# A change to a kernel

A Trainium2 kernel in Tile for eight cores. Each change is traced through the code before it is run; then its result is given, and at the end why.

## The inputs

From the reference program:

~~~python
kernel_name = 'mk_prb_d1_jaxref_r4_4d471f'
_drawn_inputs = setup_float32
def setup_float32(seed: int=0):
    np.random.seed(seed)
    _w = jnp.asarray
    def _L0_attn_setup():
        import jax, jax.numpy as jnp
        import numpy as np
        B, T, D, N, R = (2, 512, 256, 16, 64)
        key = jax.random.key(0)
        ks = jax.random.split(key, 8)
        sc = 0.02
        return {'x': jax.random.normal(ks[0], (B, T, D), jnp.float32), 'W_in': jax.random.normal(ks[1], (2 * D, D), jnp.float32) * sc, 'conv_w': jax.random.normal(ks[2], (D, 3), jnp.float32) * sc, 'W_x': jax.random.normal(ks[3], (R + 2 * N, D), jnp.float32) * sc, 'W_dt': jax.random.normal(ks[4], (D, R), jnp.float32) * sc, 'b_dt': jnp.ones((D,), jnp.float32), 'A_log': jnp.full((D, N), -2.0, jnp.float32), 'D_param': jnp.ones((D,), jnp.float32), 'W_C': jax.random.normal(ks[5], (D, N), jnp.float32) * sc, 'W_out': jax.random.normal(ks[6], (D, D), jnp.float32) * sc}
    _L0_attn_in = _L0_attn_setup()
    def _L0_ffn_setup():
        import jax, jax.numpy as jnp
        import numpy as np
        B, C, D = (2, 512, 256)
        I = 512
        E, K = (8, 2)
        CF = 1.25
        key = jax.random.key(0)
        k1, k2, k3, k4 = jax.random.split(key, 4)
        scale = 0.02
        return {'hidden_states': jax.random.normal(k1, (B, C, D), jnp.float32), 'Wg': jax.random.normal(k2, (E, D), jnp.float32) * scale, 'W1': jax.random.normal(k3, (E, D, 2 * I), jnp.float32) * scale, 'W2': jax.random.normal(k4, (E, I, D), jnp.float32) * scale}
    _L0_ffn_in = _L0_ffn_setup()
    _d = {'L0_attn_x': _L0_attn_in['x'], 'L0_attn_W_in': _L0_attn_in['W_in'], 'L0_attn_conv_w': _L0_attn_in['conv_w'], 'L0_attn_W_x': _L0_attn_in['W_x'], 'L0_attn_W_dt': _L0_attn_in['W_dt'], 'L0_attn_b_dt': _L0_attn_in['b_dt'], 'L0_attn_A_log': _L0_attn_in['A_log'], 'L0_attn_D_param': _L0_attn_in['D_param'], 'L0_attn_W_C': _L0_attn_in['W_C'], 'L0_attn_W_out': _L0_attn_in['W_out'], 'L0_ffn_Wg': _L0_ffn_in['Wg'], 'L0_ffn_W1': _L0_ffn_in['W1'], 'L0_ffn_W2': _L0_ffn_in['W2']}
    _x0 = _d['L0_attn_x']
    _d['L0_attn_x'] = jax.random.normal(jax.random.fold_in(jax.random.key(0), 1), (1, 4096, 256), dtype=_x0.dtype)
    del _x0
    return _d
def setup_float32(seed=0):
    import zlib
    import numpy as np
    out = dict(_drawn_inputs(seed))
    spreads = {'L0_attn_b_dt': (1.0, 0.6), 'L0_attn_A_log': (-2.0, 0.6), 'L0_attn_D_param': (1.0, 0.6)}
    factors = {'L0_attn_W_in': 8.0,
     'L0_attn_conv_w': 8.0,
     'L0_attn_W_x': 8.0,
     'L0_attn_W_C': 8.0,
     'L0_attn_W_out': 8.0,
     'L0_ffn_Wg': 29.056,
     'L0_ffn_W1': 25.376,
     'L0_ffn_W2': 25.32}
    for name, (base, spread) in spreads.items():
        noise = np.random.default_rng([zlib.crc32(name.encode()), seed]).standard_normal(out[name].shape)
        drawn = base * np.exp(spread * noise) if base else spread * noise
        out[name] = jnp.asarray(drawn.astype(out[name].dtype))
    for name, factor in factors.items():
        out[name] = (out[name] * factor).astype(out[name].dtype)
    return out
def setup_inputs():
    return {k: jnp.asarray(v).astype(jnp.bfloat16) for k, v in setup_float32(0).items()}
~~~

## The kernel

This version passes the check below.

~~~python
import math
from contextlib import ExitStack
import numpy as np
import ml_dtypes
import concourse.bass as bass
import concourse.tile as tile
from concourse import mybir
from concourse.expressions import smax, smin
AF = mybir.ActivationFunctionType
ALU = mybir.AluOpType
AX = mybir.AxisListType
BF = mybir.dt.bfloat16
I32 = mybir.dt.int32
F16 = mybir.dt.float16
U32 = mybir.dt.uint32
F32 = mybir.dt.float32
G8 = [list(range(8))]
T, D, E, CAP = 4096, 256, 8, 1280
NK = 4
CHK = T // NK
LN_EPS = 1e-5
DT_EPS = 1e-5
NCH = 5
def input_shard_spec():
    return {}
def _tables(nc):
    bf = ml_dtypes.bfloat16
    ident = np.eye(128, dtype=np.float32)
    upper = np.triu(np.ones((128, 128), np.float32), 1)
    sel = np.zeros((128, 2, 32), np.float32)
    for p in range(128):
        for h in range(2):
            sel[p, h, h * 16 + p // 8] = 1.0
    ramp = np.tile(np.arange(128, dtype=np.float32), (128, 1))
    cst = np.concatenate([ident, upper, sel.reshape(128, 64), ramp], axis=1)
    percore = np.zeros((8, 8, 2), np.float32)
    for c in range(8):
        for p in range(8):
            side, k = divmod(p, 4)
            gone = (side == 0 and k == 0 and c == 0) or (side == 1 and k == 3 and c == 7)
            percore[c, p, 0] = 0.0 if gone else 1.0
            percore[c, p, 1] = 1.0 if p < c else 0.0
    own = np.zeros((8, 128, NK), np.float32)
    for c in range(8):
        for k in range(NK):
            own[c, :, k] = c * 512 + k * 128 + np.arange(128) - 2048
    return (nc.inline_tensor(cst.astype(bf), name="cst_tab"),
            nc.inline_tensor(own, name="own_tab"),
            nc.inline_tensor(percore, name="percore_tab"))
def kernel(tc, ins, outs):
    nc = tc.nc
    out = outs[0]
    x = ins["L0_attn_x"]
    cst_d, own_d, pc_d = _tables(nc)
    V, S, PE, PL = nc.vector, nc.scalar, nc.tensor, nc.gpsimd
    groups = [(0, 1), (1, 4)]
    du_d = [nc.dram_tensor(f"du_d{i}", [16, 4, b - a, 8, 128], BF) for i, (a, b) in enumerate(groups)]
    x_d = nc.dram_tensor("x_d", [8, NK, 128, D], BF)
    y_d = nc.dram_tensor("y_d", [NCH, 8, 2, 128, D], BF)
    b_d = [nc.dram_tensor(f"b_d{i}", [16, b - a, 8, 128], BF) for i, (a, b) in enumerate(groups)]
    pid = nc.sync.partition_id()
    with ExitStack() as st:
        st.enter_context(tc.manual_schedule())
        cp = st.enter_context(tc.tile_pool(name="const", bufs=1))
        wk = st.enter_context(tc.tile_pool(name="work", bufs=2))
        ps = st.enter_context(tc.tile_pool(name="ps", bufs=2, space=bass.MemoryType.PSUM))
        ph = st.enter_context(tc.tile_pool(name="ph", bufs=1, space=bass.MemoryType.PSUM))
        pacc = st.enter_context(tc.tile_pool(name="pacc", bufs=1, space=bass.MemoryType.PSUM))
        def pst(shape, dt, name):
            return ps.tile(shape, dt, name=name, tag="ps")
        ab = [0]
        def pht(shape, dt, name):
            ab[0] ^= 1
            return ph.tile(shape, dt, name=name, tag=f"ph{ab[0]}")
        warm = cp.tile([128, 512], BF, name="warm")
        V.memset(warm[:], 0.0)
        S.preload_act_table_set("natural_log_exp_and_others")
        x2 = x[0]
        xt = cp.tile([128, NK, D], BF, name="xt")
        xr = x2.rearrange("(k r) d -> r k d", k=NK)
        nc.sync.dma_start(xt[:], xr[bass.ds(pid * 128, 128)])
        win = cp.tile([128, 4, D], BF, name="win")
        S.dma_start(win[:], ins["L0_attn_W_in"][:, :].rearrange("(a p) d -> p a d", p=128))
        cst = cp.tile([128, 448], BF, name="cst")
        PL.dma_start(cst[:], cst_d[:, :])
        ident = cst[:, 0:128]
        upper = cst[:, 128:256]
        sel = cst[:, 256:320].rearrange("p (h m) -> p h m", h=2)
        ramp = cst[:, 320:448]
        cw = cp.tile([128, 2, 3], BF, name="cw")
        S.dma_start(cw[:], ins["L0_attn_conv_w"][:, :].rearrange("(a p) d -> p a d", p=128))
        hal = cp.tile([8, D], BF, name="hal")
        pc = cp.tile([8, 2], F32, name="pc")
        nc.sync.dma_start(pc[:], pc_d[bass.ds(pid, 1)].rearrange("o p c -> (o p) c"))
        nc.sync.dma_start(hal[0:1], x2[bass.ds(smax(pid * 128 - 1, 0), 1)])
        nc.sync.dma_start(hal[1:4], x2[bass.ds(pid * 128 + CHK - 1, 2 * CHK + 1)][0:2 * CHK + 1:CHK])
        nc.sync.dma_start(hal[4:7], x2[bass.ds(pid * 128 + 128, 2 * CHK + 1)][0:2 * CHK + 1:CHK])
        nc.sync.dma_start(hal[7:8], x2[bass.ds(smin(pid * 128 + 128 + 3 * CHK, T - 1), 1)])
        own = cp.tile([128, NK], F32, name="own")
        wx = cp.tile([96, D], BF, name="wx")
        S.dma_start(wx[:], ins["L0_attn_W_x"][:, :])
        wg = cp.tile([8, D], BF, name="wg")
        nc.sync.dma_start(wg[:], ins["L0_ffn_Wg"][:, :])
        wdt = cp.tile([128, 2, 64], BF, name="wdt")
        PL.dma_start(wdt[:], ins["L0_attn_W_dt"][:, :].rearrange("(a p) d -> p a d", p=128))
        bdt = cp.tile([1, D], BF, name="bdt")
        PL.dma_start(bdt[:], ins["L0_attn_b_dt"][:][None])
        wc = cp.tile([128, 2, 128], BF, name="wc")
        PL.memset(wc[:], 0.0)
        PL.dma_start(wc[:, :, 96:112], ins["L0_attn_W_C"][:, :].rearrange("(a p) d -> p a d", p=128))
        alog = cp.tile([128, 2, 2], BF, name="alog")
        for h in range(2):
            for nh in range(2):
                nc.sync.dma_start(alog[:, h, nh:nh + 1],
                                  ins["L0_attn_A_log"][bass.ds(pid * 16 + h * 128, 16), nh * 8:nh * 8 + 8][:, :, None])
        dpr = cp.tile([128, 2], BF, name="dpr")
        PL.dma_start(dpr[:], ins["L0_attn_D_param"][:].rearrange("(a p) -> p a", p=128))
        wout = cp.tile([128, 2, D], BF, name="wout")
        PL.dma_start(wout[:], ins["L0_attn_W_out"][:, :].rearrange("(a p) d -> p a d", p=128))
        nc.sync.dma_start(own[:], own_d[bass.ds(pid, 1)].rearrange("o p c -> (o p) c"))
        w1 = cp.tile([128, 2, 1024], BF, name="w1")
        w2 = cp.tile([128, 4, D], BF, name="w2")
        nc.sync.dma_start(w1[:], ins["L0_ffn_W1"][bass.ds(pid, 1)].rearrange("o (k p) f -> p (o k) f", p=128))
        ones = cp.tile([128, 512], BF, name="ones")
        PL.memset(ones[:], 1.0)
        cbias = cp.tile([128, 1], F32, name="cbias")
        V.memset(cbias[:], LN_EPS)
        mv = cp.tile([128, NK + 1, 2], F32, name="mv")
        V.memset(mv[:, 0], 1.0)
        wxT = cp.tile([128, 2, 112], BF, name="wxT")
        V.memset(wxT[:], 0.0)
        cwf = cp.tile([128, 2, 3], F32, name="cwf")
        V.tensor_copy(cwf[:], cw[:])
        dg = cp.tile([128, 2, 3, 128], BF, name="dg")
        for a in range(2):
            for j in range(3):
                V.tensor_scalar(dg[:, a, j], ident, cwf[:, a, j:j + 1], None, op0=ALU.mult)
        def transposes(src_views):
            pt = pst([128, 8, 128], BF, "pt")
            for q, v in enumerate(src_views):
                PE.transpose(pt[:, q], v, ident)
            return pt
        def spin(n):
            dum = pst([128, 512], F32, "dum")
            for _ in range(n):
                PE.matmul(dum[:], warm[:, 0:128], warm[:], start=True, stop=True)
        spin(8)
        wcT = cp.tile([128, 2, 2, 3, 128], BF, name="wcT")
        pws = []
        for dk in range(2):
            pw = pht([128, 2, 512], F32, "pw")
            for a in range(2):
                PE.matmul(pw[:, a, 0:384], win[:, a, dk * 128:dk * 128 + 128], dg[:, a].rearrange("p j e -> p (j e)"), start=True, stop=True)
            pws.append(pw)
        S.copy(wcT[:, 0].rearrange("p a j e -> p a (j e)"), pws[0][:, :, 0:384])
        wdT = cp.tile([64, 2, 128], BF, name="wdT")
        wgT = cp.tile([128, 2, 8], BF, name="wgT")
        stt = cp.tile([128, NK + 1, 6], F32, name="stt")
        lnv = cp.tile([128, NK + 1], F32, name="lnv")
        rstd = cp.tile([128, NK + 1], F32, name="rstd")
        xn = cp.tile([128, NK, D], BF, name="xn")
        hn = cp.tile([8, D], BF, name="hn")
        xnT = cp.tile([128, 2, NK, 132], BF, name="xnT")
        def stats(k):
            V.bn_stats(stt[:, k + 1], xt[:, k])
            V.bn_aggr(mv[:, k + 1], stt[:, k + 1])
        def norm(k):
            V.tensor_scalar(xn[:, k], xt[:, k], mv[:, k + 1, 0:1], rstd[:, k + 1:k + 2], op0=ALU.subtract, op1=ALU.mult)
        def rs(q0, q1):
            S.activation(lnv[:, q0:q1], mv[:, q0:q1, 1], AF.Ln, bias=cbias[:])
            S.activation(rstd[:, q0:q1], lnv[:, q0:q1], AF.Exp, scale=-0.5)
        xs = cp.tile([128, 2, 512], BF, name="xs")
        xd = cp.tile([112, 512], BF, name="xd")
        du = [cp.tile([128, 4, b - a, 128], BF, name=f"du{i}") for i, (a, b) in enumerate(groups)]
        xT = cp.tile([128, NK, 2, 128], BF, name="xT")
        wzT = cp.tile([128, 2, 2, 128], BF, name="wzT")
        woT = cp.tile([128, 2, 2, 128], BF, name="woT")
        wcpT = cp.tile([128, 2, 128], BF, name="wcpT")
        sz = cp.tile([128, NK, D], BF, name="sz")
        class Coll:
            def __init__(self, stream, outs_, extra=()):
                self.extra, self.m = list(extra), 0
                self.ctx = tc.collective(replica_groups=G8, shared_outs=outs_ + self.extra, sems=2 if extra else 1, stream=stream)
                self.cc = self.ctx.__enter__()
                self.outs, self.n = outs_, 0
            def send(self, o, i, **kw):
                self.n += self.cc.remote_dma_broadcast_einops(o, i, remote_sem=self.cc.sems[0], **kw)
            def send_extra(self, o, i, **kw):
                self.m += self.cc.remote_dma_broadcast_einops(o, i, remote_sem=self.cc.sems[1], **kw)
            def done(self):
                self.cc.wait_inc(self.cc.sems[0], self.n, acquire=self.outs)
                if self.extra:
                    self.cc.wait_inc(self.cc.sems[1], self.m, acquire=self.extra)
                self.ctx.__exit__(None, None, None)
        def conv(g, part=None, pcv=None):
            k0, k1 = groups[g]
            w = (k1 - k0) * 128
            if pcv is None:
                pcv = pht([128, 2, 512], F32, "pcv")
            for a in (range(2) if part is None else (part,)):
                i = 0
                for j in range(3):
                    for dk in range(2):
                        PE.matmul(pcv[:, a, 0:w], wcT[:, dk, a, j], xnT[:, dk, k0:k1, 1 + j:129 + j], start=(i == 0), stop=(i == 5))
                        i += 1
            if part != 0:
                S.activation(xs[:, :, k0 * 128:k1 * 128], pcv[:, :, 0:w], AF.Silu)
            return pcv
        pds = {}
        def xdbl(g):
            k0, k1 = groups[g]
            cs, w = slice(k0 * 128, k1 * 128), (k1 - k0) * 128
            pxd = pst([112, 512], F32, "pxd")
            for a in range(2):
                PE.matmul(pxd[:, 0:w], wxT[:, a], xs[:, a, cs], start=(a == 0), stop=(a == 1))
            V.tensor_copy(xd[:, cs], pxd[:, 0:w])
            pd = pht([128, 2, 512], F32, "pd")
            for a in range(2):
                PE.matmul(pd[:, a, 0:w], bdt[:, a * 128:a * 128 + 128], ones[0:1, 0:w], start=True, stop=False)
                PE.matmul(pd[:, a, 0:w], wdT[:, a], xd[0:64, cs], start=False, stop=True)
            pds[g] = pd
        def dtu(g, part):
            k0, k1 = groups[g]
            cs, w = slice(k0 * 128, k1 * 128), (k1 - k0) * 128
            duf = du[g][:].rearrange("p q k t -> p q (k t)")
            if part == 0:
                pds[g] = (pds[g], wk.tile([128, 2, 384], F32, name="sp", bufs=1))
                S.activation(pds[g][1][:, :, 0:w], pds[g][0][:, :, 0:w], AF.Softplus)
                return
            sp = pds[g][1]
            V.tensor_scalar(duf[:, 0:2], sp[:, :, 0:w], DT_EPS, None, op0=ALU.add)
            V.tensor_tensor(duf[:, 2:4], duf[:, 0:2], xs[:, :, cs], op=ALU.mult)
        def fw(g, cc):
            k0, k1 = groups[g]
            cc.send(b_d[g][:], xd[64:80, k0 * 128:k1 * 128].rearrange("p (k t) -> p k t", k=k1 - k0), repeat="R n k t -> S n k R t")
            cc.send(du_d[g][:], du[g][:], rearrange="R (S a) q k t -> S a q k R t")
            cc.done()
        ld = {}
        def big(name, bufs=2):
            return wk.tile([128, 2, CHK], BF, name=name, bufs=bufs)
        def c_dt(k):
            g = 0 if k < 1 else 1
            kk = k - groups[g][0]
            dtb = big("dtb", 3)
            for nh in range(2):
                nc.sync.dma_start(dtb[:, nh], du_d[g][:, nh, kk].rearrange("a r t -> a (r t)")[:, None].to_broadcast([16, 8, CHK]))
            ld[k] = [dtb]
        def c_ub(k):
            g = 0 if k < 1 else 1
            kk = k - groups[g][0]
            ub, bb = big("ub"), big("bb")
            for nh in range(2):
                nc.sync.dma_start(bb[:, nh], b_d[g][nh * 8:nh * 8 + 8, kk].rearrange("n r t -> n (r t)")[None].to_broadcast([16, 8, CHK]))
                nc.sync.dma_start(ub[:, nh], du_d[g][:, 2 + nh, kk].rearrange("a r t -> a (r t)")[:, None].to_broadcast([16, 8, CHK]))
            ld[k] += [ub, bb]
        def c_load(k):
            c_dt(k)
            c_ub(k)
        stats(0)
        early = pacc.tile([128, 8, 128], BF, name="early", tag="b1")
        for k in range(NK):
            for dk in range(2):
                PE.transpose(early[:, 2 * k + dk], xt[:, k, dk * 128:dk * 128 + 128], ident)
        pw_ = pst([128, 8, 128], BF, "pw_")
        for a in range(2):
            PE.transpose(pw_[:, a, 0:96], wx[:, a * 128:a * 128 + 128], ident[0:96, 0:96])
            PE.transpose(pw_[0:64, 2 + a], wdt[:, a], ident)
        late = pacc.tile([128, 8, 128], BF, name="late", tag="b0")
        for dk in range(2):
            for a in range(2):
                PE.transpose(late[:, 2 * dk + a], win[:, 2 + a, dk * 128:dk * 128 + 128], ident)
                PE.transpose(late[:, 4 + 2 * dk + a], wout[:, a, dk * 128:dk * 128 + 128], ident)
        spin(5)
        stats(1)
        stats(2)
        V.tensor_scalar(hal[:], hal[:], pc[:, 0:1], None, op0=ALU.mult)
        V.bn_stats(stt[0:8, 0], hal[:])
        V.bn_aggr(mv[0:8, 0], stt[0:8, 0])
        rs(0, 2)
        S.copy(wcT[:, 1].rearrange("p a j e -> p a (j e)"), pws[1][:, :, 0:384])
        stats(3)
        rs(2, 5)
        S.copy(wxT[:, :, 0:80], pw_[:, 0:2, 0:80])
        S.copy(wxT[:, :, 96:112], pw_[:, 0:2, 80:96])
        S.copy(wdT[:], pw_[0:64, 2:4])
        S.preload_act_table_set("silu_and_others")
        norm(0)
        V.tensor_scalar(hn[:], hal[:], mv[0:8, 0, 0:1], rstd[0:8, 0:1], op0=ALU.subtract, op1=ALU.mult)
        pxn = pht([128, 8, 128], BF, "pxn")
        for dk in range(2):
            PE.transpose(pxn[:, dk], xn[:, 0, dk * 128:dk * 128 + 128], ident)
            PE.transpose(pxn[:, 2 + dk, 0:8], hn[:, dk * 128:dk * 128 + 128], ident[0:8, 0:8])
        spin(2)
        V.tensor_copy(xnT[:, :, 0, 2:130], pxn[:, 0:2])
        V.tensor_copy(xnT[:, :, :, 1], pxn[:, 2:4, 0:4])
        V.tensor_copy(xnT[:, :, :, 130], pxn[:, 2:4, 4:8])
        cfw = Coll("fw", [du_d[0][:], b_d[0][:]], extra=[x_d[:, 0:2]])
        for k in range(1, NK):
            norm(k)
        cfw.send_extra(x_d[:, 0:2], xn[:, 0:2], repeat="R p k d -> S R k p d")
        V.tensor_copy(wzT[:].rearrange("p a b d -> p (a b) d"), late[:, 0:4])
        V.tensor_copy(woT[:].rearrange("p a b d -> p (a b) d"), late[:, 4:8])
        conv(0)
        pt = transposes([xn[:, k, dk * 128:dk * 128 + 128] for dk in range(2) for k in range(1, NK)])
        spin(2)
        S.preload_act_table_set("softplus")
        xdbl(0)
        V.tensor_copy(xnT[:, :, 1:NK, 2:130], pt[:, 0:6].rearrange("p (a k) t -> p a k t", a=2))
        V.tensor_copy(xT[:].rearrange("p k a t -> p (k a) t"), early[:])
        dtu(0, 0)
        S.preload_act_table_set("silu_and_others")
        dtu(0, 1)
        fw(0, cfw)
        c_load(0)
        nc.sync.dma_start(w2[:], ins["L0_ffn_W2"][bass.ds(pid, 1)].rearrange("o (k p) f -> p (o k) f", p=128))
        pw_ = pst([128, 4, 128], BF, "pw_")
        for a in range(2):
            PE.transpose(pw_[:, a, 0:8], wg[:, a * 128:a * 128 + 128], ident[0:8, 0:8])
            PE.transpose(pw_[:, 2 + a], wc[:, a], ident)
        V.tensor_copy(wgT[:], pw_[:, 0:2, 0:8])
        V.tensor_copy(wcpT[:], pw_[:, 2:4])
        pcv = conv(1, 0)
        lps = pst([128, NK + 1, 8], F32, "lps")
        for k in range(NK):
            for dk in range(2):
                PE.matmul(lps[:, k], xT[:, k, dk], wgT[:, dk], start=(dk == 0), stop=(dk == 1))
        for dk in range(2):
            PE.matmul(lps[:, NK], ones[:, 0:128], wgT[:, dk], start=(dk == 0), stop=(dk == 1))
        conv(1, 1, pcv)
        sw = cp.tile([128, 8], F32, name="sw")
        lg = cp.tile([128, NK, 8], F32, name="lg")
        tmp = cp.tile([128, NK, 8], F32, name="tmp")
        sh = [128, NK, 8]
        V.tensor_copy(sw[:], lps[:, NK])
        V.tensor_tensor(tmp[:], sw[:, None, :].to_broadcast(sh), mv[:, 1:NK + 1, 0:1].to_broadcast(sh), op=ALU.mult)
        V.tensor_tensor(lg[:], lps[:, 0:NK], tmp[:], op=ALU.subtract)
        V.tensor_tensor(lg[:], lg[:], rstd[:, 1:NK + 1, None].to_broadcast(sh), op=ALU.mult)
        top = cp.tile([128, NK, 8], F32, name="top")
        for k in range(NK):
            V.max(top[:, k], lg[:, k])
        wh = cp.tile([128, NK, 8], U32, name="wh")
        for k in range(NK):
            V.max_index(wh[:, k], top[:, k], lg[:, k])
        e2 = cp.tile([128, NK, 2], F32, name="e2")
        V.tensor_copy(e2[:], wh[:, :, 0:2])
        sh4 = [128, NK, 2, 8]
        oh = cp.tile(sh4, F32, name="oh")
        V.tensor_tensor(oh[:], ramp[:, None, None, 0:8].to_broadcast(sh4), e2[:, :, :, None].to_broadcast(sh4), op=ALU.is_equal)
        mask = cp.tile([128, NK, 8], BF, name="mask")
        V.tensor_tensor(mask[:], oh[:, :, 0], oh[:, :, 1], op=ALU.add)
        cps = pst([1, 32], F32, "cps")
        PE.matmul(cps[:], ones[:, 0:1], mask[:].rearrange("p k e -> p (k e)"), start=True, stop=True)
        g2 = cp.tile([128, NK, 2], F32, name="g2")
        V.tensor_tensor(g2[:, :, 1], top[:, :, 1], top[:, :, 0], op=ALU.subtract)
        V.tensor_scalar(g2[:, :, 0], g2[:, :, 1], -1.0, None, op0=ALU.mult)
        S.activation(g2[:], g2[:], AF.Tanh, scale=0.5)
        cnt = cp.tile([1, 32], BF, name="cnt")
        V.tensor_copy(cnt[:], cps[:])
        cnts = cp.tile([8, NK, 8], BF, name="cnts")
        cc = Coll("cnt", [cnts[:]])
        cc.send(cnts[:].rearrange("r k e -> r (k e)"), cnt[:], repeat="R p f -> S (R p) f")
        cc.done()
        cx = Coll("xall", [x_d[:, 2:4]])
        cx.send(x_d[:, 2:4], xn[:, 2:4], repeat="R p k d -> S R k p d")
        cx.done()
        for q in range(2):
            pz = pst([128, 2, 256], F32, "pz") if q else pht([128, 2, 256], F32, "pz")
            for k in range(2):
                for dk in range(2):
                    PE.matmul(pz[:, k], xnT[:, dk, 2 * q + k, 2:130], wzT[:, dk].rearrange("p a e -> p (a e)"), start=(dk == 0), stop=(dk == 1))
            S.activation(sz[:, 2 * q:2 * q + 2], pz[:], AF.Silu)
        S.preload_act_table_set("softplus")
        cfw = Coll("fw", [du_d[1][:], b_d[1][:]])
        xdbl(1)
        dtu(1, 0)
        S.preload_act_table_set("exp_and_others")
        sc = cp.tile([128, 2, 2], F32, name="sc")
        S.activation(sc[:], alog[:], AF.Exp)
        S.mul(sc[:], sc[:], -1.0)
        dpf = cp.tile([128, 2], F32, name="dpf")
        V.tensor_copy(dpf[:], dpr[:])
        cm = cp.tile([128, 2, 512], BF, name="cm")
        dxs = cp.tile([128, 2, 512], BF, name="dxs")
        for a in range(2):
            V.tensor_scalar(dxs[:, a], xs[:, a], dpf[:, a:a + 1], None, op0=ALU.mult)
        acc = cp.tile([8, NK, 8], F32, name="acc")
        preb = cp.tile([8, NK, 8], BF, name="preb")
        acf = cp.tile([8, NK, 8], BF, name="acf")
        acl = cp.tile([8, NK, 8], BF, name="acl")
        gp = {}
        def gate_a():
            V.tensor_scalar(g2[:], g2[:], 0.5, 0.5, op0=ALU.mult, op1=ALU.add)
            V.tensor_scalar(e10[:], e2[:], float(CAP // 128), None, op0=ALU.mult)
            V.tensor_scalar(ecap[:], e2[:], 256.0, None, op0=ALU.mult)
            V.memset(acc[:, 0], 0.0)
            for k in range(1, NK):
                V.tensor_tensor(acc[:, k], acc[:, k - 1], cnts[:, k - 1], op=ALU.add)
            V.tensor_scalar(preb[:], cnts[:], pc[:, 1:2], None, op0=ALU.mult)
            V.tensor_copy(acf[:], acc[:])
            V.tensor_tensor(acl[:], acc[:], acf[:], op=ALU.subtract)
            pps = pst([128, 32], F32, "pps")
            PE.matmul(pps[:], upper, mask[:].rearrange("p k e -> p (k e)"), start=True, stop=False)
            for i, t_ in enumerate((preb, acf, acl)):
                PE.matmul(pps[:], ones[0:8, 0:128], t_[:].rearrange("p k e -> p (k e)"), start=False, stop=(i == 2))
            gp["pps"] = pps
        s8 = [128, NK, 2]
        e10, ecap, pos, lof, col, far, keep, yix = (cp.tile(s8, F32, name=n_) for n_ in ("e10", "ecap", "pos", "lof", "col", "far", "keep", "yix"))
        posi, loi = (cp.tile(s8, I32, name=n_) for n_ in ("posi", "loi"))
        yiu = cp.tile(s8, U32, name="yiu")
        lhot = cp.tile([128, NK, 2, 128], F16, name="lhot")
        rhot = cp.tile([128, NK, 2, 80], F16, name="rhot")
        tab = cp.tile([128, 8, 10], F16, name="tab")
        tabr = cp.tile([128, 8, 10], F16, name="tabr")
        tsum = cp.tile([128, 10], F32, name="tsum")
        xiu = cp.tile([128, 10], U32, name="xiu")
        def gate_b():
            V.tensor_tensor(oh[:], oh[:], gp["pps"][:].rearrange("p (k e) -> p k e", k=NK)[:, :, None].to_broadcast(sh4), op=ALU.mult)
            V.tensor_reduce(pos[:], oh[:], axis=AX.X, op=ALU.add)
            V.tensor_copy(posi[:], pos[:])
            V.tensor_scalar(loi[:], posi[:], 127, None, op0=ALU.bitwise_and)
            V.tensor_copy(lof[:], loi[:])
            V.tensor_tensor(col[:], pos[:], lof[:], op=ALU.subtract)
            V.scalar_tensor_tensor(col[:], col[:], 1.0 / 128, e10[:], op0=ALU.mult, op1=ALU.add)
            V.tensor_scalar(far[:], pos[:], float(CAP), 1000.0, op0=ALU.is_ge, op1=ALU.mult)
            V.tensor_tensor(col[:], col[:], far[:], op=ALU.add)
            tps = pst([128, 80], F32, "tps")
            c8, l8, o8 = [128, NK, 2, 80], [128, NK, 2, 128], [128, NK, 2, 80]
            V.tensor_tensor(rhot[:], ramp[:, None, None, 0:80].to_broadcast(c8), col[:, :, :, None].to_broadcast(c8), op=ALU.is_equal)
            V.tensor_tensor(lhot[:], ramp[:, None, None].to_broadcast(l8), lof[:, :, :, None].to_broadcast(l8), op=ALU.is_equal)
            PL.tensor_tensor(rhot[:], rhot[:], own[:, :, None, None].to_broadcast(c8), op=ALU.mult)
            for k in range(NK):
                for c in range(2):
                    PE.matmul(tps[:], lhot[:, k, c], rhot[:, k, c], start=(k + c == 0), stop=(k == NK - 1 and c == 1))
            S.copy(tab[:].rearrange("p e h -> p (e h)"), tps[:])
        def tab_send():
            ct = Coll("tab", [tabr[:]])
            ct.send(tabr[:], tab[:], rearrange="R p S c -> S p R c")
            ct.done()
        def gate_c():
            V.tensor_reduce(tsum[:], tabr[:].rearrange("p r c -> p c r"), axis=AX.X, op=ALU.add)
            V.tensor_scalar(xiu[:], tsum[:], 2048.0, None, op0=ALU.add)
        def gate_d():
            V.tensor_scalar(keep[:], pos[:], float(CAP), None, op0=ALU.is_lt)
            V.tensor_tensor(g2[:], g2[:], keep[:], op=ALU.mult)
            V.tensor_scalar(loi[:], posi[:], 8, None, op0=ALU.logical_shift_right)
            V.tensor_tensor(yix[:], pos[:], ecap[:], op=ALU.add)
            V.tensor_copy(lof[:], loi[:])
            V.scalar_tensor_tensor(yix[:], lof[:], 7 * 256.0, yix[:], op0=ALU.mult, op1=ALU.add)
            V.tensor_tensor(yiu[:], yix[:], keep[:], op=ALU.mult)
        def gate_e():
            g8 = [128, NK, 2, 128]
            PL.tensor_tensor(gdg[:], ident[:, None, None].to_broadcast(g8), g2[:, :, :, None].to_broadcast(g8), op=ALU.mult)
        gdg = cp.tile([128, NK, 2, 128], BF, name="gdg")
        oacc = [pacc.tile([128, 2, D], F32, name=f"oacc{q}", tag=f"b{q}") for q in range(2)]
        for q in range(2):
            PE.matmul(oacc[q][:], ident, xt[:, 2 * q:2 * q + 2], start=True, stop=False, skip_group_check=True)
        xgs, hins, pjs, hhs = {}, {}, {}, {}
        def m_gather(c):
            xg = wk.tile([128, 2, D], BF, name="xg", bufs=5)
            for i in range(2):
                PL.indirect_dma_start(out=xg[:, i], out_offset=None, in_=x_d[:].rearrange("r k p d -> (r k p) d"),
                                      in_offset=bass.IndirectOffsetOnAxis(ap=xiu[:, 2 * c + i:2 * c + i + 1], axis=0))
            xgs[c] = xg
        def m_tr(c):
            pt = pst([128, 2, 2, 128], BF, "ptr")
            for dk in range(2):
                for i in range(2):
                    PE.transpose(pt[:, dk, i], xgs[c][:, i, dk * 128:dk * 128 + 128], ident)
            xgs[c] = wk.tile([128, 2, 256], BF, name="xgT", bufs=5)
            S.copy(xgs[c][:], pt[:].rearrange("p k i t -> p k (i t)"))
        def m_half(c, o, tag):
            p = ph.tile([128, 4, 256], F32, name="p" + tag, tag=tag)
            for f in range(4):
                for dk in range(2):
                    PE.matmul(p[:, f], w1[:, dk, o + f * 128:o + f * 128 + 128], xgs[c][:, dk], start=(dk == 0), stop=(dk == 1))
            return p
        def m_inp(c):
            hins[c] = wk.tile([128, 4, 256], BF, name="hin", bufs=3)
            S.activation(hins[c][:], m_half(c, 0, "ph0")[:], AF.Gelu)
        def m_gate(c):
            hhs[c] = wk.tile([128, 4, 256], BF, name="hh", bufs=3)
            S.copy(hhs[c][:], m_half(c, 512, "ph1")[:])
        def m_mul(c):
            V.tensor_tensor(hhs[c][:], hhs[c][:], hins.pop(c)[:], op=ALU.mult)
        def m_out(c):
            po = pst([128, 2, D], F32, "pom")
            for i in range(2):
                for f in range(4):
                    PE.matmul(po[:, i], hhs[c][:, f, i * 128:i * 128 + 128], w2[:, f], start=(f == 0), stop=(f == 3))
            yo = wk.tile([128, 2, D], BF, name="yo", bufs=3)
            S.copy(yo[:], po[:])
            if c == 0:
                ycol.append(tc.collective(replica_groups=G8, shared_outs=[y_d[i] for i in range(NCH)], sems=NCH, stream="y"))
                ycol.append(ycol[0].__enter__())
            cy = ycol[1]
            y_inc = cy.remote_dma_broadcast_einops(y_d[c], yo[:], remote_sem=cy.sems[c], repeat="R p i d -> S R i p d")
            if c == NCH - 1:
                for i in range(NCH):
                    cy.wait_inc(cy.sems[i], y_inc, acquire=[y_d[i]])
                ycol[0].__exit__(None, None, None)
        ygs, ycol = {}, []
        def y_gather(k):
            yg = wk.tile([128, 2, D], BF, name="yg", bufs=4)
            for c in range(2):
                PL.indirect_dma_start(out=yg[:, c], out_offset=None, in_=y_d[:].rearrange("c r i p d -> (c r i p) d"),
                                      in_offset=bass.IndirectOffsetOnAxis(ap=yiu[:, k, c:c + 1], axis=0))
            ygs[k] = yg
        def y_comb(k):
            for c in range(2):
                PE.matmul(oacc[k // 2][:, k % 2], gdg[:, k, c], ygs[k][:, c], start=False, stop=False, skip_group_check=True)
        sprev, ats, bxs = {}, {}, {}
        def c_exp(k, i0=0, i1=4):
            for i in range(i0, i1):
                h, nh = divmod(i, 2)
                at = wk.tile([128, CHK], F32, name="at", bufs=10)
                S.activation(at[:], ld[k][0][:, h], AF.Exp, scale=sc[:, h, nh:nh + 1])
                ats[k, i] = at
        def c_bx(n):
            k, i = divmod(n, 4)
            h, nh = divmod(i, 2)
            bx = wk.tile([128, CHK], BF, name="bx", bufs=8)
            (PL if n == 1 or n >= 8 else V).tensor_tensor(bx[:], ld[k][1][:, h], ld[k][2][:, nh], op=ALU.mult)
            bxs[k, i] = bx
        def c_scan(k, i):
            s = wk.tile([128, CHK], BF, name=f"s{i}")
            init = sprev[k - 1, i][:, CHK - 1:CHK] if k else 0.0
            V.tensor_tensor_scan(s[:], ats[k, i][:], bxs[k, i][:], init, op0=ALU.mult, op1=ALU.add)
            sprev[k, i] = s
        srs, pos_ = {}, {}
        sums = {}
        def c_pe(k, i0=0, i1=4):
            if i0 == 0:
                sums[k] = ph.tile([64, 512], F32, name="pss3", tag="ph0") if k == NK - 1 else pst([64, 512], F32, "pss")
            for i in range(i0, i1):
                sv = sprev[k, i][:].rearrange("p (r q t) -> p q r t", r=8, q=2)
                for q in range(2):
                    PE.matmul(sums[k][32 * q:32 * q + 32], sel[:, i // 2], sv[:, q], start=(i == 0), stop=(i == 3), tile_position=(0, 32 * q), skip_group_check=True)
        def c_sum(k):
            ss = wk.tile([64, 8, 64], BF, name="ss")
            S.copy(ss[:].rearrange("p r t -> p (r t)"), sums[k][:])
            sr = cp.tile([128, 4, 64], BF, name=f"sr{k}")
            cb = Coll("bw", [sr[:]])
            cb.send(sr[:], ss[:], rearrange="R (c a) S t -> S (R a) c t", sizes={"c": 4})
            cb.done()
            srs[k] = sr
        def c_fin(k):
            y = wk.tile([128, 2, 128], BF, name="y")
            kt = slice(k * 128, k * 128 + 128)
            V.tensor_tensor(y[:].rearrange("p h (q t) -> p q h t", q=2), srs[k][:].rearrange("p (q h) t -> p q h t", q=2),
                            cm[:, :, kt].rearrange("p h (q t) -> p q h t", q=2), op=ALU.mult)
            V.tensor_tensor(y[:], y[:], dxs[:, :, kt], op=ALU.add)
            pos_[k] = pst([128, 256], F32, "po")
            for a in range(2):
                PE.matmul(pos_[k][:], y[:, a], woT[:, a].rearrange("p a e -> p (a e)"), start=(a == 0), stop=(a == 1))
        def c_res(k):
            res = wk.tile([128, 256], F32, name="res", bufs=4)
            V.tensor_tensor(res[:], pos_.pop(k)[:], sz[:, k], op=ALU.mult)
            return res
        ob = cp.tile([128, NK, D], BF, name="ob")
        class Outs:
            def __init__(self, ks):
                self.ks = ks
                self.og = {k: wk.tile([128, 8, D], BF, name="og") for k in ks}
            def __enter__(self):
                self.ctx = tc.collective(replica_groups=G8, shared_outs=[self.og[k][:] for k in self.ks], sems=len(self.ks), stream="out")
                self.cc = self.ctx.__enter__()
                return self
            def send(self, k):
                V.tensor_tensor(ob[:, k], oacc[k // 2][:, k % 2], rss[k][:], op=ALU.add)
                self.n = self.cc.remote_dma_broadcast_einops(self.og[k][:], ob[:, k], remote_sem=self.cc.sems[self.ks.index(k)], repeat="R p f -> S p R f")
            def __exit__(self, *a):
                for i, k in enumerate(self.ks):
                    self.cc.wait_inc(self.cc.sems[i], self.n, acquire=[self.og[k][:]])
                self.ctx.__exit__(*a)
                for k in self.ks:
                    nc.sync.dma_start(out[0, k * CHK:(k + 1) * CHK].rearrange("(r p) d -> p r d", p=128), self.og[k][:])
        def cmat(a):
            pC = pst([128, 512], F32, "pC")
            PE.matmul(pC[:], wcpT[96:112, a], xd[96:112], start=True, stop=True, tile_position=(96, 0))
            S.copy(cm[:, a], pC[:])
        nb = [0]
        def bx(n=1):
            for _ in range(n):
                if nb[0] < 16:
                    c_bx(nb[0])
                    nb[0] += 1
        def sums_of(k):
            c_pe(k)
            c_sum(k)
        def fin(k):
            c_fin(k)
            rss[k] = c_res(k)
        def m_pair(c):
            m_inp(c)
            m_gate(c)
        def m_pair(c):
            m_inp(c)
            m_gate(c)
        def m_pair(c):
            m_inp(c)
            m_gate(c)
        rss = {}
        c_exp(0)
        gate_a()
        dtu(1, 1)
        bx(2)
        fw(1, cfw)
        gate_b()
        tab_send()
        c_load(1)
        c_dt(2)
        c_exp(1)
        cmat(0)
        cmat(1)
        c_scan(0, 0)
        gate_c()
        for c in range(NCH):
            m_gather(c)
        gate_d()
        gate_e()
        c_scan(0, 1)
        bx(2)
        c_ub(2)
        c_scan(0, 2)
        c_exp(2, 0, 2)
        m_tr(0)
        c_exp(2, 2, 4)
        m_tr(1)
        spin(4)
        c_scan(0, 3)
        m_pair(0)
        m_tr(2)
        sums_of(0)
        m_pair(1)
        m_tr(3)
        m_tr(4)
        bx(4)
        c_load(3)
        bx(3)
        c_scan(1, 0)
        c_scan(1, 1)
        m_mul(0)
        m_out(0)
        m_pair(2)
        bx()
        c_scan(1, 2)
        m_mul(1)
        m_out(1)
        m_pair(3)
        bx()
        c_scan(1, 3)
        m_mul(2)
        m_out(2)
        m_pair(4)
        bx()
        c_scan(2, 0)
        m_mul(3)
        m_out(3)
        bx()
        c_exp(3, 0, 1)
        c_fin(0)
        c_scan(2, 1)
        rss[0] = c_res(0)
        m_mul(4)
        m_out(4)
        bx()
        sums_of(1)
        c_exp(3, 1, 4)
        c_scan(2, 2)
        c_scan(2, 3)
        c_scan(3, 0)
        y_gather(0)
        y_gather(1)
        sums_of(2)
        y_gather(2)
        c_fin(1)
        c_scan(3, 1)
        rss[1] = c_res(1)
        c_fin(2)
        y_comb(0)
        y_comb(1)
        with Outs((0, 1)) as oo:
            oo.send(0)
            oo.send(1)
        rss[2] = c_res(2)
        y_gather(3)
        c_scan(3, 2)
        c_pe(3, 0, 3)
        y_comb(2)
        y_comb(3)
        spin(4)
        c_scan(3, 3)
        c_pe(3, 3, 4)
        c_sum(3)
        with Outs((2, 3)) as oo:
            oo.send(2)
            fin(3)
            oo.send(3)
~~~

## The check

Each version is built for the chip and then run in the instruction-level simulator with its race detector on. The run must end, and the outputs must be finite and agree with the reference within bounds. A version can fail by a data race, a semaphore race, a deadlock, NaN or inf, wrong values, a read of memory that it has not written, or a refusal by the build. The simulator fills memory that was never written with NaN and refuses most reads of bytes that still belong to an earlier tile. Tile gives a tile its slot at its first write; tiles of one tag take their slots in the order in which the code first writes them, while other ready work may be reordered; a deadlock over slots is found when the kernel is built.

## Change 1, to the kernel above

~~~diff
--- before.py
+++ after.py
@@ -548,10 +548,11 @@
             kt = slice(k * 128, k * 128 + 128)
             V.tensor_tensor(y[:].rearrange("p h (q t) -> p q h t", q=2), srs[k][:].rearrange("p (q h) t -> p q h t", q=2),
                             cm[:, :, kt].rearrange("p h (q t) -> p q h t", q=2), op=ALU.mult)
-            V.tensor_tensor(y[:], y[:], dxs[:, :, kt], op=ALU.add)
             pos_[k] = pst([128, 256], F32, "po")
             for a in range(2):
-                PE.matmul(pos_[k][:], y[:, a], woT[:, a].rearrange("p a e -> p (a e)"), start=(a == 0), stop=(a == 1))
+                PE.matmul(pos_[k][:], dxs[:, a, kt], woT[:, a].rearrange("p a e -> p (a e)"), start=(a == 0), stop=False)
+            for a in range(2):
+                PE.matmul(pos_[k][:], y[:, a], woT[:, a].rearrange("p a e -> p (a e)"), start=False, stop=(a == 1))
         def c_res(k):
             res = wk.tile([128, 256], F32, name="res", bufs=4)
             V.tensor_tensor(res[:], pos_.pop(k)[:], sz[:, k], op=ALU.mult)
@@ -561,19 +562,24 @@
             def __init__(self, ks):
                 self.ks = ks
                 self.og = {k: wk.tile([128, 8, D], BF, name="og") for k in ks}
+            def parts(self, k):
+                return (slice(0, 64), slice(64, 128)) if k == NK - 1 else (slice(0, 128),)
             def __enter__(self):
-                self.ctx = tc.collective(replica_groups=G8, shared_outs=[self.og[k][:] for k in self.ks], sems=len(self.ks), stream="out")
+                self.keys = [(k, i) for k in self.ks for i in range(len(self.parts(k)))]
+                self.ctx = tc.collective(replica_groups=G8, shared_outs=[self.og[k][:] for k in self.ks], sems=len(self.keys), stream="out")
                 self.cc = self.ctx.__enter__()
                 return self
             def send(self, k):
                 V.tensor_tensor(ob[:, k], oacc[k // 2][:, k % 2], rss[k][:], op=ALU.add)
-                self.n = self.cc.remote_dma_broadcast_einops(self.og[k][:], ob[:, k], remote_sem=self.cc.sems[self.ks.index(k)], repeat="R p f -> S p R f")
+                for i, p in enumerate(self.parts(k)):
+                    self.n = self.cc.remote_dma_broadcast_einops(self.og[k][p], ob[p, k], remote_sem=self.cc.sems[self.keys.index((k, i))], repeat="R p f -> S p R f")
             def __exit__(self, *a):
-                for i, k in enumerate(self.ks):
-                    self.cc.wait_inc(self.cc.sems[i], self.n, acquire=[self.og[k][:]])
+                for j, (k, i) in enumerate(self.keys):
+                    self.cc.wait_inc(self.cc.sems[j], self.n, acquire=[self.og[k][self.parts(k)[i]]])
                 self.ctx.__exit__(*a)
-                for k in self.ks:
-                    nc.sync.dma_start(out[0, k * CHK:(k + 1) * CHK].rearrange("(r p) d -> p r d", p=128), self.og[k][:])
+                for k, i in self.keys:
+                    p = self.parts(k)[i]
+                    nc.sync.dma_start(out[0, k * CHK:(k + 1) * CHK].rearrange("(r p) d -> p r d", p=128)[p], self.og[k][p])
         def cmat(a):
             pC = pst([128, 512], F32, "pC")
             PE.matmul(pC[:], wcpT[96:112, a], xd[96:112], start=True, stop=True, tile_position=(96, 0))
@@ -632,8 +638,6 @@
         m_tr(2)
         sums_of(0)
         m_pair(1)
-        m_tr(3)
-        m_tr(4)
         bx(4)
         c_load(3)
         bx(3)
@@ -641,7 +645,9 @@
         c_scan(1, 1)
         m_mul(0)
         m_out(0)
+        m_tr(3)
         m_pair(2)
+        m_tr(4)
         bx()
         c_scan(1, 2)
         m_mul(1)
@@ -679,20 +685,20 @@
         c_fin(2)
         y_comb(0)
         y_comb(1)
-        with Outs((0, 1)) as oo:
+        c_pe(3, 0, 2)
+        with Outs((0, 1, 2)) as oo:
             oo.send(0)
             oo.send(1)
-        rss[2] = c_res(2)
-        y_gather(3)
-        c_scan(3, 2)
-        c_pe(3, 0, 3)
-        y_comb(2)
+            rss[2] = c_res(2)
+            y_gather(3)
+            y_comb(2)
+            c_scan(3, 2)
+            oo.send(2)
+        c_pe(3, 2, 3)
         y_comb(3)
-        spin(4)
         c_scan(3, 3)
         c_pe(3, 3, 4)
         c_sum(3)
-        with Outs((2, 3)) as oo:
-            oo.send(2)
+        with Outs((3,)) as oo:
             fin(3)
             oo.send(3)
~~~

### Trace

1. The diff, hunk by hunk.
 - `c_fin`: the `V.tensor_tensor(y[:], y[:], dxs...)` add is dropped. Two matmuls on `dxs[:, a, kt]` are put into the `po` group in its place (tag `ps`).
 - `Outs`: `parts(k)` splits k=3 into partitions 0:64 and 64:128. Semaphores are indexed by `(k, i)`, and sends, waits and out DMAs are made per part.
 - `m_tr(3)` and `m_tr(4)` move later (tag `ps`, `xgT` with 5 slots).
 - Tail: `c_pe(3, 0, 2)` moves up (tag `ph0`). `Outs((0, 1))` becomes `Outs((0, 1, 2))`, with `c_res(2)`, `y_gather(3)`, `y_comb(2)`, `c_scan(3, 2)` and `oo.send(2)` inside. `spin(4)` goes, and the last block is `Outs((3,))`. Tag `og` is touched.

2. `c_fin`. Previously the result was (sr*cm + dxs) @ woT; now it is dxs @ woT + (sr*cm) @ woT, which is equal up to bf16 rounding. Is the group well formed? The order is dxs a=0 with start=True, dxs a=1 with start and stop False, y a=0 with both False, y a=1 with stop=True. There is one start, on the first matmul, over the whole [128, 256] fp32 output (1 KiB of one 2 KiB bank). The PSUM page of the Trainium skill says the first matmul clears the written-bits and the rest accumulate, so the sum is right. Operands: `dxs[:, a, kt]` is [128, 128] bf16 in SBUF, contiguous in the free dim, and the moving side is [128, 256] bf16. `dxs` is written by the loop `V.tensor_scalar(dxs[:, a], ...)` long before. Legal and written.

3. `m_tr` moves. `m_pair(2)` reads `xgs[2]`, made by `m_tr(2)`, which stays before `m_pair(1)`. `m_tr(3)` now stands before `m_pair(2)` and `m_pair(3)` reads it; `m_tr(4)` stands before `m_pair(3)` and `m_pair(4)` reads it. `ptr` is read by the `S.copy` right after its transposes, so a `ps` slot is freed without help from later code. `xgT` has 5 slots for 5 tiles. Every read still has its writer ahead of it.

4. `c_pe(3, 0, 2)`. It reads `sprev[3, 0]` and `sprev[3, 1]`; `c_scan(3, 0)` and `c_scan(3, 1)` both precede it. `sums[3]` takes tag `ph0`, whose last user was `m_half(4, 0, "ph0")`, read by the Gelu in `m_inp(4)`, long before. `c_pe(3, 2, 3)` follows `c_scan(3, 2)`, and `c_pe(3, 3, 4)` follows `c_scan(3, 3)`. The start flag falls only on i=0 and stop only on i=3, per 32-partition quadrant. No other tile shares that bank between the calls, so the partial sums survive.

5. `ps` slots in the tail. `c_fin(1)` takes one and `c_res(1)` frees it. `c_fin(2)` takes one and `c_res(2)`, inside the block, frees it. `y_comb` writes `oacc`, not `ps`. At most two are live, and no `ps` reader stands behind a third allocation.

6. `y_comb(2)` and `oo.send(2)`. `y_comb(2)` uses `ygs[2]`, from `y_gather(2)` earlier, with 4 `yg` slots for 4 tiles. `oo.send(2)` reads `oacc[1][:, 0]` after it and `rss[2]` after `c_res(2)`. `y_comb(3)` later writes `oacc[1][:, 1]`, in the same bank; Tile orders same-bank accesses of two engines within a tensor, so the read of half 0 and the write of half 1 do not collide.

7. Parts and semaphores. For `Outs((0, 1, 2))`, keys are (0,0), (1,0), (2,0): three semaphores, all parts full, one `self.n`. For `Outs((3,))`, keys are (3,0) and (3,1), both of 64 partitions, so the last `self.n` fits both. `out[0, 3072:4096]` rearranged to [128, 8, 256] and cut at 0:64 and 64:128 covers every row once. The counts agree.

8. `og` slots. Are there enough for three tiles at once? The line is `wk.tile([128, 8, D], BF, name="og") for k in ks`, with no `bufs`, and `wk` is `tc.tile_pool(name="work", bufs=2)`. All three tiles bear one name and so one tag with 2 slots (4096 bytes per partition each). In the starting version each block held two tiles: (0, 1) filled both slots, the block's out DMAs released them, and then (2, 3) took them. Now one block holds og[0], og[1] and og[2].

9. First writes: og[0] by `oo.send(0)` takes slot 0; og[1] by `oo.send(1)` takes slot 1; og[2] by `oo.send(2)` needs slot 0 back. If `shared_outs` claims the tiles on entry instead, the third claim fails to find a slot even earlier. What releases og[0]? Its last accessor is `nc.sync.dma_start(out[...], self.og[k][p])` in `__exit__`. That DMA is written after the loop `self.cc.wait_inc(self.cc.sems[j], self.n, ...)` over all three keys and after `self.ctx.__exit__`.

10. Can that DMA run before og[2] is written? The wait on `sems[2]` is met only when every core's `oo.send(2)` has landed, and that send cannot be issued without a slot for og[2]. The exit of the collective stands behind that wait, and the out DMA of og[0] stands behind the exit. So send(2) needs the slot of og[0]; the slot needs the DMA; the DMA is written behind the exit; the exit needs send(2). `tc.manual_schedule()` is entered, so each engine keeps its own written order. The internals of the collective's exit are not printed, but the written order already places the release behind the send that needs it.

11. Is there another route to a third slot? `wk.tile` elsewhere gives explicit counts (`bufs=10`, `bufs=5`, `bufs=4`) where more than two are live; `og` has none. The second block, `Outs((3,))`, would need just one, but comes after the cycle.

12. Weighing: the arithmetic, PSUM groups, moved transposes and split semaphores hold. The three simultaneously live `og` tiles on two slots form a cycle that does not depend on timing, and it would be met while the kernel is built, before any data is computed. The forecast is a deadlock over slots.

Verdict before the run: it deadlocks (chance of passing: 4 in 100).

### Result

The version deadlocked.

~~~text
concourse.bass_interp.DeadlockException: Deadlock detected!
Tile og_1016 (needed by I-1018, InstRemoteDMABroadcastHostgenTriggerAnt from kernel.py::570) is waiting for a slot of tag 'og' (without tag= or offset=, a tile's tag is its name) of pool 'work' (bufs=2); all of that tag's slots are held by og_1014, og_1015.
If the tiles on a line above must be live at the same time, raise bufs= for their tag or give some of them another tag.
Core 0, ins I-1019, InstRegisterAlu from kernel.py::570 deadlocked waiting for instruction I-1018, InstRemoteDMABroadcastHostgenTriggerAnt from kernel.py::570 to start in instruction I-1019
Core 0, ins I-1021, InstRemoteDMABroadcastHostgenTriggerAnt from kernel.py::575 deadlocked waiting for instruction I-1018, InstRemoteDMABroadcastHostgenTriggerAnt from kernel.py::570 to complete in instruction I-1021
Core 0, ins I-1021, InstRemoteDMABroadcastHostgenTriggerAnt from kernel.py::575 deadlocked waiting for instruction I-1019, InstRegisterAlu from kernel.py::570 to start in instruction I-1021
Core 0, ins I-1023, InstRemoteDMABroadcastHostgenTriggerAnt from kernel.py::575 deadlocked waiting for instruction I-1021, InstRemoteDMABroadcastHostgenTriggerAnt from kernel.py::575 to start in instruction I-1023
Core 0, ins I-1028, InstRegisterMove from kernel.py::505 deadlocked waiting for instruction I-1023, InstRemoteDMABroadcastHostgenTriggerAnt from kernel.py::575 to start in instruction I-1028
Core 0, ins I-1029, InstDMACopy from kernel.py::505 deadlocked waiting for instruction I-1028, InstRegisterMove from kernel.py::505 to start in instruction I-1029
Core 0, ins I-1031, InstRegisterMove from kernel.py::505 deadlocked waiting for instruction I-1029, InstDMACopy from kernel.py::505 to start in instruction I-1031
Core 0, ins I-1032, InstDMACopy from kernel.py::505 deadlocked waiting for instruction I-1031, InstRegist
~~~

## Trying a fix

Steps 8 to 10 found it: `og_1016` is the third tile, tag 'og' has bufs=2, and `og_1014` and `og_1015` hold both slots. I-1018 stands at line 570, `self.cc = self.ctx.__enter__()`, so the claim falls on entry, step 9's other case. The third tile needs a slot of its own.

~~~diff
--- before.py
+++ after.py
@@ -562,5 +562,5 @@
             def __init__(self, ks):
                 self.ks = ks
-                self.og = {k: wk.tile([128, 8, D], BF, name="og") for k in ks}
+                self.og = {k: wk.tile([128, 8, D], BF, name="og", tag="bb" if k == 2 else "og") for k in ks}
             def parts(self, k):
                 return (slice(0, 64), slice(64, 128)) if k == NK - 1 else (slice(0, 128),)
~~~

og[2] takes a slot of tag bb: also 4096 bytes per partition, two slots, no added space. The last bb tiles are read by products 8 to 15, all written before the block, so a slot comes free without its sends. og[0] and og[1] keep both og slots; og[3] follows their out DMAs. Risks are peers' writes into a reused slot and a fault in the split sends that the deadlock hid. A pass is likely. Chance of passing: 82 in 100.

The patched version passed the check.

The pass confirms that, with og[2] in tag `bb`, the opening of `Outs((0, 1, 2))` finds its slots, and that the split sends hold in the check; the patched version was not run on a chip. The patch cures the fault for the check and keeps the three-tile block. It gives up only og[2]'s independence from the `bb` readers. Tag `ub`, with equal slots and readers, is another place; `bufs=3` on `og` would take 4096 more bytes per partition.

## Why change 1 failed

Tiles of one tag share that tag's `bufs` slots, as the message says, and every tile listed in `shared_outs` must hold its slot before the collective opens. A slot whose release lies behind that opening therefore cannot serve it. Before the change, `Outs((0, 1))` and `Outs((2, 3))` listed two tiles each, which is what `bufs=2` allows, and the second block could wait for the first block's output reads.

On a chip. The build stops while the instructions are being ordered, so no program exists and nothing reaches a chip.

The trace in hindsight. The forecast was right, and step 8 decided it. Step 9's "og[0] by `oo.send(0)` takes slot 0" is false: the shortage stands at the collective's opening, before any send; its second sentence, on `shared_outs`, allowed for this. Step 10's "So send(2) needs the slot of og[0]" is false likewise, and so are its closing words "the send that needs it": the opening needs it. Step 10's "The exit of the collective stands behind that wait" is false as well, and with it "the exit needs send(2)": by default `wait_inc` executes nothing, and each key's `acquire` covers only that key's part, so og[0]'s output read waits for `sems[0]`, not for all three. The cycle needs only the opening; the sends and the output reads stand behind it. The failing version never ran what steps 2 to 7 check, but the patched version keeps those lines unchanged and passed.

To carry over. When collective blocks are merged, count the tiles listed in one `shared_outs` against the `bufs` of their tag: all must hold slots when the collective opens, and none of them is released before that opening.
